# A change to a kernel

A Trainium2 kernel in Tile. Each change is traced through the code before it is run; then its result is given, and at the end why.

## The inputs

From the reference program:

~~~python
kernel_name = 'mk_adj_resnorm_d2_adj_512_8be6e3'
def setup_inputs(seed: int = 0):
    np.random.seed(seed)
    _w = jnp.asarray
    def _rec_inputs():
        import jax
        import jax.numpy as jnp
        _gk = jax.random.key(seed)
        x = -0.001547 + 1.001 * jax.random.normal(jax.random.fold_in(_gk, 1), (128, 128, 512), jnp.float32)
        _w = (1.0 + jnp.arange(128, dtype=jnp.float32)) ** -0.5
        _w = _w / _w.mean()
        _pij = jnp.clip(0.125 * _w[:, None] * _w[None, :], 0.0, 1.0)
        _a = jax.random.uniform(jax.random.fold_in(_gk, 2), (128, 128)) < _pij
        _a = jnp.logical_or(_a, jnp.swapaxes(_a, -1, -2))
        _a = jnp.logical_or(_a, jnp.eye(128, dtype=bool))
        _af = _a.astype(jnp.float32)
        _af = _af * jax.random.uniform(jax.random.fold_in(_gk, 3), (128, 128), jnp.float32, 0.05, 0.237401)
        adj = _af
        return x, adj
    x, adj = _rec_inputs()
    def _L0_gnn_setup():
        import jax, jax.numpy as jnp
        import numpy as np
        key = jax.random.key(seed)
        k1, k2, k3, k4 = jax.random.split(key, 4)
        B, D, N = (4, 128, 512)
        scale = 1.0 / np.sqrt(2 * D)
        x = jax.random.normal(k1, (B, D, N), dtype=jnp.float32)
        W1 = jax.random.normal(k2, (D, D), dtype=jnp.float32) * scale
        W2 = jax.random.normal(k3, (D, D), dtype=jnp.float32) * scale
        b = jax.random.normal(k4, (D,), dtype=jnp.float32) * scale
        return {'x': x, 'W1': W1, 'W2': W2, 'b': b}
    _L0_gnn_all = _L0_gnn_setup()
    _L0_gnn_in = {k: v for k, v in _L0_gnn_all.items() if k in ('b', )}
    del _L0_gnn_all
    def _L1_gnn_setup():
        import jax, jax.numpy as jnp
        import numpy as np
        B, N, D, H = (16, 1025, 512, 8)
        LN_EPS = 1e-05
        def _make_mask(key, n):
            n_proto = n - 1
            adj = jax.random.bernoulli(key, 0.03, (n_proto, n_proto)).astype(jnp.float32)
            adj = jnp.clip(adj + adj.T + jnp.eye(n_proto, dtype=jnp.float32), 0.0, 1.0)
            mask = jnp.zeros((n, n), dtype=jnp.float32)
            mask = mask.at[0, :].set(1.0).at[:, 0].set(1.0)
            mask = mask.at[1:, 1:].set(adj)
            return mask
        key = jax.random.key(seed)
        ks = jax.random.split(key, 7)
        s = 1.0 / np.sqrt(D)
        return {'x': jax.random.normal(ks[0], (B, N, D), dtype=jnp.float32), 'w_qkv': jax.random.uniform(ks[1], (D, 3 * D), dtype=jnp.float32, minval=-s, maxval=s), 'w_proj': jax.random.uniform(ks[2], (D, D), dtype=jnp.float32, minval=-s, maxval=s), 'b_proj': jnp.zeros((D,), dtype=jnp.float32), 'ln_gamma': jnp.ones((D,), dtype=jnp.float32), 'ln_beta': jnp.zeros((D,), dtype=jnp.float32), 'attn_mask': _make_mask(ks[3], N)}
    _L1_gnn_all = _L1_gnn_setup()
    _L1_gnn_in = {k: v for k, v in _L1_gnn_all.items() if k in ('w_qkv', 'w_proj', 'b_proj', 'ln_gamma', 'ln_beta', )}
    del _L1_gnn_all
    return {
        "x": x,
        "adj": adj,
        "L0_gnn_b": _L0_gnn_in["b"],
        "L1_gnn_w_qkv": _L1_gnn_in["w_qkv"],
        "L1_gnn_w_proj": _L1_gnn_in["w_proj"],
        "L1_gnn_b_proj": _L1_gnn_in["b_proj"],
        "L1_gnn_ln_gamma": _L1_gnn_in["ln_gamma"],
        "L1_gnn_ln_beta": _L1_gnn_in["ln_beta"],
    }
~~~

## The kernel

This version passes the check below.

~~~python
from contextlib import ExitStack
import concourse.bass as bass
import concourse.tile as tile
from concourse import mybir
from concourse.bass import ds, ts
from concourse.masks import make_identity
from concourse._compat import with_exitstack
F32 = mybir.dt.float32
AF = mybir.ActivationFunctionType
ALU = mybir.AluOpType
AX = mybir.AxisListType
@with_exitstack
def kernel_body(
    ctx: ExitStack,
    tc: tile.TileContext,
    x: bass.AP,
    adj: bass.AP,
    l0_b: bass.AP,
    w_qkv: bass.AP,
    w_proj: bass.AP,
    b_proj: bass.AP,
    ln_gamma: bass.AP,
    ln_beta: bass.AP,
    out: bass.AP,
):
    nc = tc.nc
    B, P, D = x.shape
    H = 8
    HD = D // H
    KC = D // P
    G = 4
    GT = G * P
    HT = GT // 2
    HE = D // 2
    NG = B // G
    NP = H // 2
    Q = 4
    QS = P // Q
    LA = 10
    EPS = 1e-5
    SCALE = HD ** -0.5
    const = ctx.enter_context(tc.tile_pool(name="const", bufs=1))
    sb = ctx.enter_context(tc.tile_pool(name="sb", bufs=1))
    small = ctx.enter_context(tc.tile_pool(name="small", bufs=4))
    dram = ctx.enter_context(tc.tile_pool(name="dram", bufs=3, space=bass.MemoryType.DRAM))
    psum = ctx.enter_context(tc.tile_pool(name="psum", bufs=1, space=bass.MemoryType.PSUM))
    pin = tc.keep_in_program_order
    def pe(*args, **kwargs):
        pin(nc.tensor.matmul(*args, **kwargs))
    def tt(eng, dst, a, b, op):
        pin(eng.tensor_tensor(dst, a, b, op))
    adj_sb = const.tile([P, P], F32, name="adj_sb")
    pin(nc.sync.dma_start(out=adj_sb, in_=adj))
    bias0 = const.tile([P, 1], F32, name="bias0")
    pin(nc.sync.dma_start(out=bias0, in_=l0_b.unsqueeze(1)))
    def broadcast(name, src):
        t = const.tile([P, D], F32, name=name)
        pin(nc.scalar.dma_start(out=t, in_=src.partition_broadcast(P)))
        return t
    be_bc = broadcast("be_bc", ln_beta)
    bp_bc = broadcast("bp_bc", b_proj)
    ga_bc = broadcast("ga_bc", ln_gamma)
    xs = {}
    FIRST = ("x", "x", "x", "x", "z", "z", "xr", "xr")
    def load(f):
        tag = FIRST[f] if f < len(FIRST) else "x"
        t = sb.tile([P, D], F32, tag=tag, name=f"x_{f}", bufs=4 if tag == "x" else 2)
        pin(nc.sync.dma_start(out=t, in_=x[f]))
        xs[f] = t
    def weight_load(w, src, col1, col2, cols, width):
        rows = src.rearrange("(d c p) e -> d p c e", d=2, p=P)
        for i, d, col in ((0, 0, col1), (3, 0, col2), (1, 1, col1), (2, 1, col2)):
            pin(
                nc.sync.dma_start(
                    out=w[:, i, :, ds(cols, width)], in_=rows[d, :, :, ds(col + cols, width)]
                )
            )
    def weight_sums(w, cols, width):
        t = w[:, :, :, ds(cols, width)]
        b11, b21, b22, b12 = (t[:, i] for i in range(4))
        tt(nc.gpsimd, t[:, 4], b12, b11, ALU.subtract)
        tt(nc.gpsimd, t[:, 6], b22, b12, ALU.subtract)
        tt(nc.gpsimd, t[:, 5], b22, t[:, 4], ALU.subtract)
        tt(nc.gpsimd, t[:, 3], b21, t[:, 5], ALU.subtract)
    WQK = [P, 7, 2, D]
    wqk = sb.tile(WQK, F32, tag="wqk", name="wqk")
    wv = const.tile([P, 7, 2, HE], F32, name="wv")
    wp = const.tile([P, 7, 2, HE], F32, name="wp")
    for f in range(4):
        load(f)
    weight_load(wqk, w_qkv, 0, D, 0, HE)
    load(4)
    weight_load(wqk, w_qkv, 0, D, HE, HE)
    for f in range(5, 8):
        load(f)
    ident = const.tile([P, P], F32, name="ident")
    make_identity(nc, ident)
    mhalf = const.tile([P, 1], F32, name="mhalf")
    pin(nc.gpsimd.memset(mhalf, -0.5))
    adjT = const.tile([P, P], F32, name="adjT")
    pt0 = psum.tile([P, P], F32, tag="po", name="pt0")
    pin(nc.tensor.transpose(pt0, adj_sb, ident))
    pin(nc.vector.tensor_copy(adjT, pt0))
    mask = const.tile([P, P], F32, name="mask")
    pin(nc.vector.tensor_scalar(mask, adj_sb, 0.0, -3.0e38, ALU.is_equal, ALU.mult))
    class Unit:
        def __init__(self, name, lefts, mm, out):
            self.name, self.lefts, self.mm, self.out = name, lefts, mm, out
            self.banks, self.snaps = {}, {}
        def product(self, i):
            bank, first = {1: (1, True), 6: (1, False), 7: (1, False), 2: (2, True),
                           5: (3, True), 3: (3, False), 4: (4, True)}[i]
            if first:
                self.banks[bank] = psum.tile(
                    [P, 2, HT], F32, tag=f"b{bank}", name=f"b{bank}_{self.name}"
                )
            self.mm(self.banks[bank], i - 1, self.lefts[i], first)
        def snap(self, k):
            t = sb.tile([P, 2, HT], F32, tag=f"u{k}", name=f"u{k}_{self.name}")
            pin(nc.scalar.copy(t, self.banks[1]))
            self.snaps[k] = t
        def result(self, half, col):
            bank, k = {(0, 0): (2, 1), (0, 1): (3, 2), (1, 0): (4, 3), (1, 1): (3, 3)}[half, col]
            pin(
                nc.vector.tensor_tensor(
                    self.out[half, col], self.banks[bank], self.snaps[k], ALU.add
                )
            )
    def left_sums(name, a11, a12, a21, a22):
        s = [
            sb.tile([P, 2, HT], F32, tag=f"{name[0]}s{k}", name=f"s{k}_{name}") for k in range(1, 5)
        ]
        return dict(zip((1, 2, 3, 4, 5, 6, 7), (a11, a12, s[3], a22, s[0], s[1], s[2]))), (
            (s[0], a21, a22, ALU.add),
            (s[1], s[0], a11, ALU.subtract),
            (s[2], a11, a21, ALU.subtract),
            (s[3], a12, s[1], ALU.subtract),
        )
    def run_sums(sums, eng=None):
        for dst, a, b, op in sums:
            tt(eng or nc.gpsimd, dst, a, b, op)
    def weight_stationary(w, cols):
        def mm(bank, i, left, first):
            for k in range(2):
                for c in range(2):
                    pe(
                        bank[:, k],
                        lhsT=w[:, i, c, ds(cols + k * P, P)],
                        rhs=left[:, c],
                        start=first and k == 0 and c == 0,
                        stop=True,
                        skip_group_check=True,
                    )
        return mm
    def tokens_stationary(w):
        def mm(bank, i, left, first):
            for k in range(2):
                for c in range(2):
                    pe(
                        bank[:, k],
                        lhsT=left[:, c, ts(k, P)],
                        rhs=w[:, i, c],
                        start=first and k == 0 and c == 0,
                        stop=True,
                        skip_group_check=True,
                    )
        return mm
    NC = 6
    stat_of = {}
    def bn(src, mv, k):
        st = small.tile([P, 6], F32, tag="st", name=f"st_{k}_{mv.name}")
        pin(nc.vector.bn_stats(st, src))
        pin(nc.vector.bn_aggr(mv[:, k], st))
    def finish_stats(mv, keys):
        n = len(keys)
        if n == 0:
            return
        sh = small.tile([P, NC], F32, tag="sh", name=f"sh_{mv.name}")
        pin(nc.vector.tensor_scalar(sh[:, :n], mv[:, :n, 0], -1.0, None, ALU.mult))
        rs = small.tile([P, NC], F32, tag="rs", name=f"rs_{mv.name}")
        pin(nc.gpsimd.tensor_scalar(rs[:, :n], mv[:, :n, 1], EPS, None, ALU.add))
        tt(nc.gpsimd, rs[:, :n], rs[:, :n], mhalf.to_broadcast([P, n]), ALU.pow)
        tt(nc.gpsimd, sh[:, :n], sh[:, :n], rs[:, :n], ALU.mult)
        for k, key in enumerate(keys):
            stat_of[key] = rs[:, k : k + 1], sh[:, k : k + 1]
    def normalize(dst, src, key):
        rs, sh = stat_of.pop(key)
        pin(nc.scalar.activation(dst, src, AF.Identity, bias=sh, scale=rs))
    pas, rr, x1s, xts, x1T, spill = {}, {}, {}, {}, {}, {}
    def l0_mm(f, tag="pa"):
        pas[f] = psum.tile([P, D], F32, tag=tag, name=f"pa_{f}")
        pe(pas[f], lhsT=adjT, rhs=xs[f], start=True, stop=True)
    def l0_max(f):
        amax = small.tile([P, 1], F32, tag="amax", name=f"amax_{f}")
        pin(nc.vector.tensor_reduce(amax, pas.pop(f), AX.X, ALU.max))
        rr[f] = small.tile([P, 1], F32, tag="r", name=f"r_{f}")
        pin(nc.vector.tensor_scalar(rr[f], amax, bias0, 0.0, ALU.add, ALU.max))
    def l0_add(f):
        pin(nc.scalar.activation(xs[f], xs[f], AF.Identity, bias=rr.pop(f)))
    def l0_norm(f):
        if f == 2 * G - 1:
            x1s[f] = sb.tile([P, KC, P], F32, tag="pT", name=f"x1_{f}").rearrange("p c b -> p (c b)")
        else:
            x1s[f] = sb.tile([P, D], F32, tag="x1", name=f"x1_{f}", bufs=2)
        normalize(x1s[f], xs.pop(f), ("y", f))
    def l0_transpose(f):
        g, j = divmod(f, G)
        if j == 0:
            xts[g] = sb.tile([P, Q, KC, G, QS], F32, tag="xt", name=f"xt_{g}")
        pin(
            nc.vector.transpose(
                xts[g][:, :, :, j].rearrange("p q c b -> p c q b"),
                x1s[f].rearrange("p (c q a) -> p c q a", c=KC, q=Q),
            )
        )
    def l0_transpose_pe(f):
        g, j = divmod(f, G)
        if j == 0:
            x1T[g] = sb.tile([P, KC, G, Q, QS], F32, tag="x1T", name=f"x1T_{g}", bufs=2)
        ps = psum.tile([P, KC, P], F32, tag=f"pss{j % 2}", name=f"pt_{f}")
        for c in range(KC):
            pin(nc.tensor.transpose(ps[:, c], x1s[f][:, ts(c, P)], ident))
        pin(nc.scalar.copy(x1T[g][:, :, j].rearrange("p c i b -> p c (i b)"), ps))
    def l0_move(g, part):
        if part == 0:
            x1T[g] = sb.tile([P, KC, G, Q, QS], F32, tag="x1T", name=f"x1T_{g}", bufs=2)
        for i in range(2 * part, 2 * part + 2):
            for q in range(Q):
                pin(
                    nc.sync.dma_start(
                        out=x1T[g][ds(q * QS, QS), :, :, i], in_=xts[g][ds(i * QS, QS), q]
                    )
                )
    def l0_spill(f):
        t = x1s.pop(f)
        tt(nc.gpsimd, t, t, be_bc, ALU.add)
        spill[f] = dram.tile([P, D], F32, tag="spill", name=f"spill_{f}", bufs=24)
        pin(nc.sync.dma_start(out=spill[f], in_=t))
    x_lefts, qk, vs = {}, {}, {}
    def x_sums(g):
        t = x1T.pop(g).rearrange("p c j i b -> p c (j i b)")
        blocks = [t[:, ds(2 * d, 2), ds(h * HT, HT)] for h in range(2) for d in range(2)]
        x_lefts[g], sums = left_sums(f"x_{g}", *blocks)
        return sums
    def qk_unit(g, q):
        for h in range(2):
            qk[g, q, h] = sb.tile([P, 2, 2, HT], F32, tag="qk", name=f"qk_{g}_{q}_{h}", bufs=6)
        out = {(h, c): qk[g, q, h][:, c] for h in range(2) for c in range(2)}
        return Unit(f"qk_{g}_{q}", x_lefts[g], weight_stationary(wqk, 2 * q * P), out)
    def v_unit(g):
        for h in range(2):
            vs[g, h] = sb.tile([P, 2, D], F32, tag="v", name=f"v_{g}_{h}", bufs=3)
        out = {(h, c): vs[g, h][:, :, ds(c * HE, HE)] for h in range(2) for c in range(2)}
        return Unit(f"v_{g}", x_lefts.pop(g), tokens_stationary(wv), out)
    pss, prob, psums, pT, pos, oT = {}, {}, {}, {}, {}, {}
    def place(b):
        g, j = divmod(b, G)
        return g, j // 2, j % 2
    def scores(b):
        g, h, jj = place(b)
        pss[b] = [
            psum.tile([P, NP, P], F32, tag=f"pss{par}", name=f"pss{par}_{b}") for par in range(2)
        ]
        for pr in range(NP):
            for par in range(2):
                t = qk[g, pr // 2, h][ds(par * HD, HD), :, pr % 2, ts(jj, P)]
                pe(pss[b][par][:, pr], lhsT=t[:, 0], rhs=t[:, 1], start=True, stop=True)
    def softmax_max(b):
        s = sb.tile([P, 2, NP, P], F32, tag="s", name=f"s_{b}")
        for par in range(2):
            pin(
                nc.vector.scalar_tensor_tensor(
                    s[:, par],
                    pss[b][par],
                    SCALE,
                    mask.unsqueeze(1).to_broadcast([P, NP, P]),
                    ALU.mult,
                    ALU.add,
                )
            )
        del pss[b]
        prob[b] = s.rearrange("p a h m -> p (a h) m")
        nmax = small.tile([P, H], F32, tag="nmax", name=f"nmax_{b}")
        pin(nc.vector.tensor_reduce(nmax, prob[b], AX.X, ALU.max, negate=True))
        return nmax
    def softmax_exp(b, nmax):
        psums[b] = small.tile([P, H], F32, tag="sums", name=f"sums_{b}")
        for i in range(H):
            pin(
                nc.scalar.activation(
                    prob[b][:, i],
                    prob[b][:, i],
                    AF.Exp,
                    bias=nmax[:, i : i + 1],
                    accum_out=psums[b][:, i : i + 1],
                )
            )
    def softmax_div(b):
        rec = small.tile([P, H], F32, tag="rec", name=f"rec_{b}")
        pin(nc.vector.reciprocal(rec, psums.pop(b)))
        p = prob[b]
        tt(nc.vector, p, p, rec.unsqueeze(2).to_broadcast([P, H, P]), ALU.mult)
    def prob_transpose(b):
        u = sb.tile([P, Q, H, QS], F32, tag="pu", name=f"pu_{b}")
        pin(
            nc.vector.transpose(
                u.rearrange("p q h b -> p h q b"),
                prob.pop(b).rearrange("p h (q a) -> p h q a", q=Q),
            )
        )
        return u
    def prob_move(b, u):
        hop = dram.tile([Q, QS, Q, H * QS], F32, tag="hop", name=f"hop_{b}")
        pin(
            nc.sync.dma_start(
                out=hop.rearrange("i a q f -> (i a) (q f)"), in_=u.rearrange("p q h b -> p (q h b)")
            )
        )
        pT[b] = sb.tile([P, Q, H, QS], F32, tag="pT", name=f"pT_{b}")
        for q in range(Q):
            pin(
                nc.sync.dma_start(
                    out=pT[b][ds(q * QS, QS)].rearrange("a i h b -> a i (h b)"),
                    in_=hop[:, :, q].rearrange("i a f -> a i f"),
                )
            )
    def attend(b):
        g, h, jj = place(b)
        v, t = vs[g, h], pT.pop(b)
        pos[b] = psum.tile([P, NP, P], F32, tag="po", name=f"po_{b}")
        for pr in range(NP):
            for par in range(2):
                pe(
                    pos[b][ds(par * HD, HD), pr],
                    lhsT=v[:, jj, ds((2 * pr + par) * HD, HD)],
                    rhs=t[:, :, par * NP + pr],
                    start=True,
                    stop=True,
                )
    def attend_copy(b):
        g, h, jj = place(b)
        if jj == 0:
            oT[g, h] = sb.tile([P, KC, HT], F32, tag="oT", name=f"oT_{g}_{h}", bufs=3)
        pin(nc.scalar.copy(oT[g, h][:, :, ts(jj, P)], pos.pop(b)))
    o_lefts, os_ = {}, {}
    def o_sums(g):
        blocks = [oT[g, h][:, ds(2 * d, 2)] for h in range(2) for d in range(2)]
        o_lefts[g], sums = left_sums(f"o_{g}", *blocks)
        run_sums(sums)
    def o_unit(g):
        for h in range(2):
            os_[g, h] = sb.tile([P, 2, D], F32, tag="o", name=f"o_{g}_{h}", bufs=3)
        out = {(h, c): os_[g, h][:, :, ds(c * HE, HE)] for h in range(2) for c in range(2)}
        return Unit(f"o_{g}", o_lefts.pop(g), tokens_stationary(wp), out)
    def last_load():
        w = sb.tile(WQK, F32, tag="wqk", name="wlast")[:, :2].rearrange("p a b e -> p (a b) e")
        pin(nc.sync.dma_start(out=w, in_=w_proj.rearrange("(c p) e -> p c e", p=P)))
        return w
    def last_project(b, w):
        g, h, jj = place(b)
        pp = psum.tile([P, D], F32, tag="pa", name=f"pp_{b}")
        for c in range(KC):
            pe(pp, lhsT=oT[g, h][:, c, ts(jj, P)], rhs=w[:, c], start=c == 0, stop=c == KC - 1)
        if jj == 0:
            t = sb.tile([P, 2, 2, HT], F32, tag="qk", name=f"o_{g}_{h}", bufs=6)
            os_[g, h] = t.rearrange("p a b e -> p a (b e)")
        return pp
    zs, xr = {}, {}
    def o_of(b):
        g, h, jj = place(b)
        return os_[g, h][:, jj]
    def tail_bias(b):
        if place(b)[0] < NG - 1:
            tt(nc.gpsimd, o_of(b), o_of(b), bp_bc, ALU.add)
    def tail_reload(b):
        tag, bufs = ("xr", 2) if b < B - 2 * G else ("x", 4)
        xr[b] = sb.tile([P, D], F32, tag=tag, name=f"xr_{b}", bufs=bufs)
        pin(nc.sync.dma_start(out=xr[b], in_=spill.pop(b)))
    def tail_inner(b):
        tag = "z" if b < B - 2 * G or b % 2 else "x1"
        zs[b] = sb.tile([P, D], F32, tag=tag, name=f"z_{b}", bufs=2)
        normalize(zs[b], o_of(b), ("o", b))
    def tail_residual(b, eng):
        tt(eng, zs[b], zs[b], ga_bc, ALU.mult)
        tt(eng, zs[b], zs[b], o_of(b), ALU.add)
        tt(eng, zs[b], zs[b], xr.pop(b), ALU.add)
    def tail_outer(b):
        z = zs.pop(b)
        normalize(z, z, ("z", b))
        pin(nc.sync.dma_start(out=out[b], in_=z))
    units = {-3: (qk_unit, 0, 0), -2: (qk_unit, 0, 1), -1: (v_unit, 0)}
    for g in range(1, NG):
        units[G * (g - 1)] = (qk_unit, g, 0)
        units[G * (g - 1) + 2] = (qk_unit, g, 1)
        units[G * (g - 1) + 3] = (v_unit, g)
    for g in range(NG - 1):
        units[G * (g + 1) + 1] = (o_unit, g)
    l0_at = {s: [s + LA] for s in range(-1, B - LA)}
    l0_at.update({-8: [0], -7: [1], -6: [2], -5: [3], -4: [4], -3: [5, 6, 7], -2: [8]})
    l0_banks = {6: "pss0", 7: "po"}
    tail_at = {b + 2 * G - 1: [b] for b in range(B - 3 * G + 2)}
    tail_at.update(
        {
            B - 4: [B - 11, B - 10],
            B - 3: [B - 9],
            B - 2: [B - 4, B - 6],
            B - 1: [B - 3, B - 5],
            B: [B - 2, B - 8],
            B + 1: [B - 1, B - 7],
        }
    )
    ok = lambda b: 0 <= b < B
    before = None
    for s in range(-8, B + 4):
        g, j = divmod(s, G)
        fs, ns = l0_at.get(s, []), l0_at.get(s - 1, [])
        cur = None
        if s == -3:
            xsums = x_sums(0)
        if s in units:
            make, *which = units[s]
            cur = make(*which)
        ta, tb, tcs = (tail_at.get(t, []) for t in (s, s - 1, s - 2))
        mv = small.tile([P, NC, 2], F32, tag="mv", name=f"mv_{s + LA}")
        keys = []
        late = j == 3
        def transposes():
            for n in ns:
                if n >= G:
                    l0_transpose(n)
        def add_beta():
            for n in ns:
                l0_spill(n)
        if s == B - 5:
            wlast = last_load()
        if s == -5:
            weight_load(wv, w_qkv, 2 * D, 2 * D + HE, 0, HE)
        if s == -4:
            weight_load(wp, w_proj, 0, HE, 0, HE)
        if ok(s):
            scores(s)
        for f in fs:
            l0_mm(f, l0_banks.get(f, "pa"))
        if before:
            before.snap(3)
            before.result(1, 1)
        for b in tcs:
            tail_outer(b)
        if s == -3:
            load(8)
            load(9)
        elif s > -3 and fs and ok(fs[-1] + 2):
            load(fs[-1] + 2)
        for b in ta:
            tail_reload(b)
        for n in ns:
            l0_norm(n)
            if n < G:
                l0_transpose_pe(n)
        for b in tb:
            tail_inner(b)
        if s == -7:
            weight_sums(wqk, 0, HE)
        if s == -5:
            weight_sums(wqk, HE, HE)
        if s == -3:
            weight_sums(wv, 0, HE)
        if s == -1:
            weight_sums(wp, 0, HE)
        if ok(s):
            nmax = softmax_max(s)
        if s == -3:
            run_sums(xsums, nc.vector)
        if before:
            before.result(1, 0)
        if j == 0 and 0 < g + 1 < NG:
            run_sums(xsums[2:3])
        for b in ta:
            tail_bias(b)
        for b in tb:
            tail_residual(b, nc.gpsimd if s < B else nc.vector)
        if cur:
            cur.product(1)
            cur.snap(1)
            cur.product(2)
        if ok(s):
            softmax_exp(s, nmax)
        if cur:
            cur.result(0, 0)
        for f in fs:
            l0_max(f)
            l0_add(f)
        if not late:
            transposes()
        if before:
            before.product(3)
            before.result(0, 1)
        if j == 0 and 0 < g + 1 < NG:
            run_sums(xsums[3:])
        if j == 2 and 0 < g + 2 < NG:
            l0_move(g + 2, 0)
        if not late:
            add_beta()
        if ok(s - 1):
            attend(s - 1)
            attend_copy(s - 1)
            if s > B - G:
                pp = last_project(s - 1, wlast)
        if j == 0 and 0 <= g - 1 < NG - 1:
            o_sums(g - 1)
        if cur:
            cur.product(6)
            cur.snap(2)
            cur.product(5)
        for b in ta:
            if b < B - G:
                bn(o_of(b), mv, len(keys))
                keys.append(("o", b))
        if ok(s):
            softmax_div(s)
            u = prob_transpose(s)
            prob_move(s, u)
        if j == 2 and 0 < g + 2 < NG:
            l0_move(g + 2, 1)
        if s > B - G and ok(s - 1):
            tt(nc.vector, o_of(s - 1), pp, bp_bc, ALU.add)
            bn(o_of(s - 1), mv, len(keys))
            keys.append(("o", s - 1))
        if late:
            transposes()
        if cur:
            cur.product(4)
            cur.product(7)
        for b in tb:
            bn(zs[b], mv, len(keys))
            keys.append(("z", b))
        for f in fs:
            bn(xs[f], mv, len(keys))
            keys.append(("y", f))
        if j == 3 and 0 < g + 2 < NG:
            xsums = x_sums(g + 2)
            run_sums(xsums[:2])
        if late:
            add_beta()
        finish_stats(mv, keys)
        before = cur
_INS = [
    "x",
    "adj",
    "L0_gnn_b",
    "L1_gnn_w_qkv",
    "L1_gnn_w_proj",
    "L1_gnn_b_proj",
    "L1_gnn_ln_gamma",
    "L1_gnn_ln_beta",
]
_OUTS = [((128, 128, 512), "float32")]
def kernel(**inputs):
    import numpy as _np
    import concourse.bacc as _bacc
    import concourse.tile as _tile
    from concourse import mybir as _mybir
    from concourse.bass_utils import run_bass_kernel_spmd as _run
    nc = _bacc.Bacc("TRN2", target_bir_lowering=False, num_devices=1)
    arrays, args = {}, []
    for name in _INS:
        a = _np.ascontiguousarray(inputs[name])
        arrays[f"in_{name}_dram"] = a
        args.append(
            nc.dram_tensor(
                f"in_{name}_dram", a.shape, _mybir.dt.from_np(a.dtype), kind="ExternalInput"
            ).ap()
        )
    for i, (shape, dtype) in enumerate(_OUTS):
        dt = _mybir.dt.from_np(_np.dtype(dtype))
        args.append(nc.dram_tensor(f"out_{i}_dram", shape, dt, kind="ExternalOutput").ap())
    with _tile.TileContext(nc) as tc:
        kernel_body(tc, *args)
    r = _run(nc, [arrays], core_ids=[0])
    got = tuple(r.results[0][f"out_{i}_dram"] for i in range(len(_OUTS)))
    return got[0]
~~~

## The check

Each version is built for the chip and then run in the instruction-level simulator with its race detector on. The run must end, and the outputs must be finite and agree with the reference within bounds. A version can fail by a data race, a semaphore race, a deadlock, NaN or inf, wrong values, a read of memory that it has not written, or a refusal by the build. The simulator fills memory that was never written with NaN and refuses most reads of bytes that still belong to an earlier tile. Tile gives a tile its slot at its first write; tiles of one tag take their slots in the order in which the code first writes them, while other ready work may be reordered; a deadlock over slots is found when the kernel is built.

## Change 1, to the kernel above

~~~diff
--- before.py
+++ after.py
@@ -53,19 +53,16 @@
     pin(nc.sync.dma_start(out=adj_sb, in_=adj))
     bias0 = const.tile([P, 1], F32, name="bias0")
     pin(nc.sync.dma_start(out=bias0, in_=l0_b.unsqueeze(1)))
-    def broadcast(name, src):
+    def broadcast(queue, name, src):
         t = const.tile([P, D], F32, name=name)
-        pin(nc.scalar.dma_start(out=t, in_=src.partition_broadcast(P)))
+        pin(queue.dma_start(out=t, in_=src.partition_broadcast(P)))
         return t
-    be_bc = broadcast("be_bc", ln_beta)
-    bp_bc = broadcast("bp_bc", b_proj)
-    ga_bc = broadcast("ga_bc", ln_gamma)
     xs = {}
     FIRST = ("x", "x", "x", "x", "z", "z", "xr", "xr")
-    def load(f):
+    def load(f, queue=nc.sync):
         tag = FIRST[f] if f < len(FIRST) else "x"
         t = sb.tile([P, D], F32, tag=tag, name=f"x_{f}", bufs=4 if tag == "x" else 2)
-        pin(nc.sync.dma_start(out=t, in_=x[f]))
+        pin(queue.dma_start(out=t, in_=x[f]))
         xs[f] = t
     def weight_load(w, src, col1, col2, cols, width):
         rows = src.rearrange("(d c p) e -> d p c e", d=2, p=P)
@@ -87,12 +84,14 @@
     wv = const.tile([P, 7, 2, HE], F32, name="wv")
     wp = const.tile([P, 7, 2, HE], F32, name="wp")
     for f in range(4):
-        load(f)
+        load(f, nc.sync if f % 2 else nc.scalar)
+    be_bc = broadcast(nc.scalar, "be_bc", ln_beta)
     weight_load(wqk, w_qkv, 0, D, 0, HE)
     load(4)
+    load(5)
     weight_load(wqk, w_qkv, 0, D, HE, HE)
-    for f in range(5, 8):
-        load(f)
+    load(6)
+    load(7)
     ident = const.tile([P, P], F32, name="ident")
     make_identity(nc, ident)
     mhalf = const.tile([P, 1], F32, name="mhalf")
@@ -198,10 +197,9 @@
     def l0_add(f):
         pin(nc.scalar.activation(xs[f], xs[f], AF.Identity, bias=rr.pop(f)))
     def l0_norm(f):
-        if f == 2 * G - 1:
-            x1s[f] = sb.tile([P, KC, P], F32, tag="pT", name=f"x1_{f}").rearrange("p c b -> p (c b)")
-        else:
-            x1s[f] = sb.tile([P, D], F32, tag="x1", name=f"x1_{f}", bufs=2)
+        tag = {2: "pu", 3: "s", 6: "pu", 7: "pT"}.get(f, "x1")
+        bufs = 2 if tag == "x1" else 1
+        x1s[f] = sb.tile([P, D], F32, tag=tag, name=f"x1_{f}", bufs=bufs)
         normalize(x1s[f], xs.pop(f), ("y", f))
     def l0_transpose(f):
         g, j = divmod(f, G)
@@ -238,7 +236,7 @@
         pin(nc.sync.dma_start(out=spill[f], in_=t))
     x_lefts, qk, vs = {}, {}, {}
     def x_sums(g):
-        t = x1T.pop(g).rearrange("p c j i b -> p c (j i b)")
+        t = x1T[g].rearrange("p c j i b -> p c (j i b)")
         blocks = [t[:, ds(2 * d, 2), ds(h * HT, HT)] for h in range(2) for d in range(2)]
         x_lefts[g], sums = left_sums(f"x_{g}", *blocks)
         return sums
@@ -388,16 +386,35 @@
         z = zs.pop(b)
         normalize(z, z, ("z", b))
         pin(nc.sync.dma_start(out=out[b], in_=z))
-    units = {-3: (qk_unit, 0, 0), -2: (qk_unit, 0, 1), -1: (v_unit, 0)}
+    for f, tag in enumerate(("pa", "po", "b3", "b4")):
+        l0_mm(f, tag)
+    mv0 = [small.tile([P, NC, 2], F32, tag="mv", name=f"mv_first_{k}") for k in range(2)]
+    for f in range(G):
+        l0_max(f)
+        l0_add(f)
+        if f > 0:
+            bn(xs[f - 1], mv0[(f - 1) // 2], (f - 1) % 2)
+        if f == 2:
+            finish_stats(mv0[0], [("y", 0), ("y", 1)])
+    bn(xs[3], mv0[1], 1)
+    finish_stats(mv0[1], [("y", 2), ("y", 3)])
+    weight_sums(wqk, 0, HE)
+    for f in range(2):
+        l0_norm(f)
+        l0_transpose_pe(f)
+    units = {-2: (qk_unit, 0, 0), -1: (qk_unit, 0, 1), 0: (v_unit, 0)}
     for g in range(1, NG):
-        units[G * (g - 1)] = (qk_unit, g, 0)
+        units[G * (g - 1) + (g == 1)] = (qk_unit, g, 0)
         units[G * (g - 1) + 2] = (qk_unit, g, 1)
         units[G * (g - 1) + 3] = (v_unit, g)
     for g in range(NG - 1):
         units[G * (g + 1) + 1] = (o_unit, g)
-    l0_at = {s: [s + LA] for s in range(-1, B - LA)}
-    l0_at.update({-8: [0], -7: [1], -6: [2], -5: [3], -4: [4], -3: [5, 6, 7], -2: [8]})
-    l0_banks = {6: "pss0", 7: "po"}
+    left_at = {units_at: g for units_at, (make, g, *q) in units.items() if q == [0] and g > 0}
+    l0_at = {s: [s + LA] for s in range(B - LA)}
+    l0_at.update({-2: [4, 5, 6, 7], -1: [8, 9]})
+    l0_banks = {5: "po", 6: "pss0", 7: "pss1", 9: "po"}
+    move_at = {G * (g - 2) + 2: g for g in range(2, NG)}
+    move_at[-1] = 1
     tail_at = {b + 2 * G - 1: [b] for b in range(B - 3 * G + 2)}
     tail_at.update(
         {
@@ -411,69 +428,67 @@
     )
     ok = lambda b: 0 <= b < B
     before = None
-    for s in range(-8, B + 4):
+    for s in range(-2, B + 4):
         g, j = divmod(s, G)
         fs, ns = l0_at.get(s, []), l0_at.get(s - 1, [])
+        if s == -2:
+            xsums = x_sums(0)
         cur = None
-        if s == -3:
-            xsums = x_sums(0)
         if s in units:
             make, *which = units[s]
             cur = make(*which)
         ta, tb, tcs = (tail_at.get(t, []) for t in (s, s - 1, s - 2))
         mv = small.tile([P, NC, 2], F32, tag="mv", name=f"mv_{s + LA}")
         keys = []
-        late = j == 3
+        late = j == 3 and s > 0
         def transposes():
             for n in ns:
-                if n >= G:
-                    l0_transpose(n)
+                l0_transpose(n)
         def add_beta():
             for n in ns:
                 l0_spill(n)
         if s == B - 5:
             wlast = last_load()
-        if s == -5:
-            weight_load(wv, w_qkv, 2 * D, 2 * D + HE, 0, HE)
-        if s == -4:
-            weight_load(wp, w_proj, 0, HE, 0, HE)
         if ok(s):
             scores(s)
-        for f in fs:
-            l0_mm(f, l0_banks.get(f, "pa"))
+        if s > -2:
+            for f in fs:
+                l0_mm(f, l0_banks.get(f, "pa"))
         if before:
             before.snap(3)
             before.result(1, 1)
         for b in tcs:
             tail_outer(b)
-        if s == -3:
-            load(8)
-            load(9)
-        elif s > -3 and fs and ok(fs[-1] + 2):
+        if s < 0:
+            load(12 + 2 * s)
+            load(13 + 2 * s)
+        elif fs and ok(fs[-1] + 2):
             load(fs[-1] + 2)
+        if s == -2:
+            weight_load(wv, w_qkv, 2 * D, 2 * D + HE, 0, HE)
+        if s == -1:
+            weight_load(wp, w_proj, 0, HE, 0, HE)
+            ga_bc = broadcast(nc.sync, "ga_bc", ln_gamma)
+            bp_bc = broadcast(nc.sync, "bp_bc", b_proj)
         for b in ta:
             tail_reload(b)
         for n in ns:
             l0_norm(n)
-            if n < G:
-                l0_transpose_pe(n)
         for b in tb:
             tail_inner(b)
-        if s == -7:
-            weight_sums(wqk, 0, HE)
-        if s == -5:
+        if s == -2:
+            for n in range(2):
+                l0_spill(n)
             weight_sums(wqk, HE, HE)
-        if s == -3:
+        if s == -1:
             weight_sums(wv, 0, HE)
-        if s == -1:
+        if s == 2:
             weight_sums(wp, 0, HE)
         if ok(s):
             nmax = softmax_max(s)
-        if s == -3:
-            run_sums(xsums, nc.vector)
         if before:
             before.result(1, 0)
-        if j == 0 and 0 < g + 1 < NG:
+        if s in left_at:
             run_sums(xsums[2:3])
         for b in ta:
             tail_bias(b)
@@ -483,6 +498,15 @@
             cur.product(1)
             cur.snap(1)
             cur.product(2)
+        if s == -2:
+            for n in range(2, G):
+                l0_norm(n)
+                l0_transpose_pe(n)
+            run_sums(xsums, nc.vector)
+            for f in fs:
+                l0_mm(f, l0_banks.get(f, "pa"))
+            for n in range(2, G):
+                l0_spill(n)
         if ok(s):
             softmax_exp(s, nmax)
         if cur:
@@ -495,10 +519,10 @@
         if before:
             before.product(3)
             before.result(0, 1)
-        if j == 0 and 0 < g + 1 < NG:
+        if s in left_at:
             run_sums(xsums[3:])
-        if j == 2 and 0 < g + 2 < NG:
-            l0_move(g + 2, 0)
+        if s in move_at:
+            l0_move(move_at[s], 0)
         if not late:
             add_beta()
         if ok(s - 1):
@@ -520,8 +544,8 @@
             softmax_div(s)
             u = prob_transpose(s)
             prob_move(s, u)
-        if j == 2 and 0 < g + 2 < NG:
-            l0_move(g + 2, 1)
+        if s in move_at:
+            l0_move(move_at[s], 1)
         if s > B - G and ok(s - 1):
             tt(nc.vector, o_of(s - 1), pp, bp_bc, ALU.add)
             bn(o_of(s - 1), mv, len(keys))
@@ -537,8 +561,8 @@
         for f in fs:
             bn(xs[f], mv, len(keys))
             keys.append(("y", f))
-        if j == 3 and 0 < g + 2 < NG:
-            xsums = x_sums(g + 2)
+        if s + 1 in left_at:
+            xsums = x_sums(left_at[s + 1])
             run_sums(xsums[:2])
         if late:
             add_beta()
~~~

### Trace

**Step 1. Hunks in order.**
- `broadcast` takes a queue. The three early broadcasts are removed, and `be_bc` returns after four loads. `load` takes a queue.
- Frames 0 and 2 load on scalar, frames 1 and 3 on sync. Frame 5 loads earlier.
- `l0_norm`: x1 tiles 2 and 6 use tag `pu`, 3 uses `s`, 7 uses `pT`, the rest `x1`.
- `x_sums` reads `x1T[g]` without a pop.
- A new prologue runs `l0_mm` for frames 0..3 in `pa`, `po`, `b3`, `b4`. It then does stats, weight sums, and norm plus PE transpose of 0 and 1.
- Units for group 0 move from -3, -2, -1 to -2, -1, 0. `qk_unit(1,0)` moves from 0 to 1. `left_at` and `move_at` are new.
- The loop starts at -2, with frames 4..7 at s=-2 and 8, 9 at s=-1. `late` needs s > 0.
- Weight loads and the `ga_bc`/`bp_bc` broadcasts move to s=-2 and -1. `weight_sums(wp)` moves to s=2.
- At s=-2, norm and transpose of 2 and 3, `run_sums` and `l0_mm` come after `cur.product(2)`.

**Step 2. Prologue PSUM.** `pt0` holds `po` and is read by the `adjT` copy before `pa_1` takes `po`. `pa_2` and `pa_3` hold `b3` and `b4`, each one 2 KiB bank. Their last reads are `l0_max(2)` and `l0_max(3)`, issued before any unit. `b3_qk_0_0` is first written at `cur.product(5)` in s=-2. No tile is asked for before its predecessor has all its readers in the code.

**Step 3. Partial `x1T[0]`.** Does `x_sums(0)` at the top of s=-2 lead to a read of frames 2 and 3 too soon? It only builds views. `cur.product(1)` reads a11 and `cur.product(2)` reads a12. Both are the `h=0` block, tokens 0..255, which is frames 0 and 1, already written by `l0_transpose_pe(0)` and `(1)`. Frames 2 and 3 are then written into the same `x1T[0]`, which the missing pop keeps available, and `run_sums(xsums, nc.vector)` follows. Products 6, 5, 4 and 7 come after it, so the operands exist.

**Step 4. Borrowed tags.** `pu`: x1_2 is last read by `l0_spill(2)` at s=-2, x1_6 is written at s=-1 and spilled at s=-1, and pu_0 comes at s=0. `s`: x1_3 is spilled at s=-2, before s_0 at s=0. `pT`: x1_7 is spilled at s=-1, before pT_0. A [P, D] fp32 tile is 2 KiB against the 4 KiB of each of these tags, so space does not grow.

**Step 5. x loads.** x_8, x_9 and x_10, x_11 reuse the slots of 0..3, whose norms are at the prologue and s=-2. At s=0, `load(12)` is written before `l0_norm(8)`. Could that be a cycle? The load sits on sync and waits for x_8's readers. The norm sits on ScalarE and needs stats from s=-1, which depend only on earlier loads. It is a delay and nothing more.

**Step 6. Moves and lefts.** At s=-1, `late` is false because s is not above 0, so frames 4..7 are transposed before `l0_move(1, 0)`. For g=2, `move_at[2] = 2`, and frames 8..11 are transposed at s=0, 0, 1, 2. For g=3 the move is at 6, with frame 15 transposed at s=6.
`left_at` is {1: 1, 4: 2, 8: 3, ...}. At the end of s=0, `x_sums(1)` rewrites s0 and s1 after v(0)'s products 5 and 6. At s=1, s2 is rewritten after product 7 of s=0, and s3 after `before.product(3)`. These hold.

**Step 7. When is a unit complete?** In its own step a unit writes only `result(0,0)`. In the next step the order is `before.snap(3)`, `before.result(1, 1)`, `before.result(1, 0)`, then, after `softmax_exp` and the l0 work, `before.product(3)` and `before.result(0, 1)`.
For v(0) at s=0, `result(0,1)` comes in s=1 ahead of `attend(0)`. Both column halves of `vs[0,0]` are therefore ready.

**Step 8. Is qk(0,1) ready for `scores(0)`?** `units` has `-1: (qk_unit, 0, 1)`. At s=-1 it writes `out[0,0]`, which is `qk[0,1,0][:, 0]`. The remaining half-0 output, `out[0,1] = qk[0,1,0][:, 1]`, is written by `before.result(0, 1)` in s=0.
At s=0, `scores(0)` is reached near the top, before any `before.` line. `place(0)` gives g=0, h=0, jj=0. For pr=2 and 3, `qk[g, pr // 2, h]` is `qk[0,1,0]`, and `rhs=t[:, 1]` is its column half 1, tokens 0..127.
In the code those bytes have no writer before this read.

**Step 9. Could scheduling rescue the read?** Dependencies follow the order of accesses in the code, so the later `result(0,1)` is ordered after this read as a write after read. PE instructions are pinned through `pe`, and `before.product(3)` comes later on that same queue, so the data cannot exist when the scores matmul runs.
The old schedule had qk(0,1) at -2, so its `result(0,1)` fell in s=-1. In steady state, qk(g,1) at 4(g-1)+2 finishes at 4(g-1)+3, one step before `scores(4g)`. Only group 0 breaks.

**Step 10. What do the bytes hold?** Tag `qk` has 6 buffers. `qk_0_1_0` is among the first four tiles to take a slot, so no earlier qk tile filled that half. Column half 0 is written and half 1 never was. The matmul for pr=2 reads unwritten SBUF, which holds the NaN fill.

**Step 11. Remaining places.** `weight_sums(wp)` at s=2 precedes the first `o_unit` at s=5. `ga_bc` and `bp_bc` are loaded at s=-1, before the first tail at s=7. `wv` sums at s=-1 precede v(0). At s=-1 `pa_9` takes `po` after `pa_5`, and `pss0_0` at s=0 follows `pa_6`. None of these shows a fault or a slot cycle.

**Step 12. Weighing.** The one fault found is certain on every schedule: `scores(0)` reads `qk[0,1,0][:, 1]` before `before.result(0, 1)` writes it. No build-time deadlock or refusal was found ahead of it. The forecast is a read of never-written memory; NaN in the output would be the consequence if the read itself were let through.

Verdict before the run: it reads memory that it has not written, or goes out of bounds (chance of passing: 3 in 100).

### Result

The version read memory that it had not written, or went out of bounds.

~~~text
RuntimeError: Attempt to read data for sbuf tensor qk_0_1_0_320 (id: 72) accessed memory that's uninitialized
~~~

## Trying a fix

Step 8 already finds this fault: `qk_0_1_0` in the message is its half-0 tile of group 0, pair block 1; the suffix `320` and id 72 only label it. The repair must finish `qk(0,1)` before `scores(0)`, so its remaining work moves to the end of s=-1.

~~~diff
--- before.py
+++ after.py
@@ -568,4 +568,11 @@
             add_beta()
         finish_stats(mv, keys)
+        if s == -1:
+            cur.snap(3)
+            cur.result(1, 1)
+            cur.result(1, 0)
+            cur.product(3)
+            cur.result(0, 1)
+            cur = None
         before = cur
 _INS = [
~~~

All four outputs of `qk(0,1)` are now written before `scores(0)`. The order of snaps, products and results stays that of other units, and `before` is None at s=0, so nothing repeats. Product 3 still follows `result(1,1)` in bank b3. No tile or slot is added, and v(0) takes the four banks afterwards. `vs[0,0]` still completes before `attend(0)`. The remaining risk is a later fault that the early stop hid. Chance of passing: 88 in 100.

The patched version passed the check.

The run confirms that completing `qk(0,1)` at s=-1 removes the read of unwritten bytes and that no later fault stops this version; the patched version was not run on a chip. The patch cures the fault: the writer now precedes the reader. It gives up the place of the unit's last snap, results and product inside s=0, behind `scores(0)`. The same five calls on `before`, followed by `before = None`, directly before `scores(s)` at s=0, untested, would also supply the order; without `before = None` the later `before` lines would add product 3 into its bank a second time.

## Why change 1 failed

The rule is that a tile's bytes need a writer earlier in the code than their reader. Refusing the unwritten read is the check's part; the order comes from the code, and it would harm a chip too (not run): the scores of four heads of batch 0 would use whatever SBUF held. Before the change, `qk_unit(0, 1)` stood at -2 and was completed in s=-1, one step ahead of `scores(0)`, and that lead protected these lines.

The trace in hindsight. The forecast was right. Step 8 decided it by placing `scores(0)` ahead of every `before.` line in s=0, and step 9 closed the escape through scheduling, since `product(3)` follows on the pinned PE order. Step 10's slot count holds: `qk_0_1_0` is among the first four tiles on a tag with 6 buffers. The patched version keeps the borrowed tags, the partial `x1T[0]` reads and the new `left_at` and `move_at`, and it passes with them, so the doubts of steps 3 to 6 are settled for the simulator only.

To carry over. When a software-pipelined prologue is shortened by moving a unit one step later, find the step and line where its last output half is written, and compare it with the first reader's place inside that same step.
